# A change to a kernel

A Trainium2 kernel in raw Bass. Each change is traced through the code before it is run; then its result is given, and at the end why.

## The inputs

From the reference program:

~~~python
kernel_name = 'mk_decoder_preln_d1_seqx_r4_5aa9d0'
~~~

The reference program's inputs, by name, type and shape:

~~~text
x: float32 [8, 100, 256]
ctx_1024: float32 [8, 361, 256]
L0_attn_Wq: float32 [256, 256]
L0_attn_bq: float32 [256]
L0_attn_Wk: float32 [256, 256]
L0_attn_bk: float32 [256]
L0_attn_Wv: float32 [256, 256]
L0_attn_bv: float32 [256]
L0_attn_Wo: float32 [256, 256]
L0_attn_bo: float32 [256]
L0_attn_token_positions: int32 [512]
L0_xattn_W: float32 [256, 256]
L0_xattn_b: float32 [256]
L0_ffn_Wg: float32 [256, 8]
L0_ffn_W1: float32 [8, 256, 512]
L0_ffn_W2: float32 [8, 512, 256]
~~~

## The kernel

This version passes the check below. Parts that the changes do not touch are left out, as marked.

~~~python
import concourse.bass as bass
from concourse import mybir
from concourse.alu_op_type import AluOpType as ALU
from contextlib import ExitStack
B, S, D = 8, 100, 256
H, DK = 16, 16
M = 361
E, F = 8, 512
KC = D // 128
FC = F // 128
MC = [128, 128, M - 256]
CAP = B * S // E
EPS = 1e-5
QKW = 2 * D
# ... lines 15 to 20 stand in the diff
ROUNDS = (CAP + 7) // 8
SLOT = 128
NT = (B * S + E * (SLOT - 1)) // SLOT
CODED = 5
HOME = 2 * KC * F
NL = (B * S + SLOT - 1) // SLOT
R16 = 0
RA, RB = 64, 72
RSP = 80
RTOT, RLOW = 144, 208
RCW = 272
def decoder_layer(nc, x, ctx_t, ctx_n, wqkv_t, wo_t, biases, bv_cols, rope, w_x, b_x, wg, w1, w2,
                  router_const, tie_order, before, steps, out):
    fp32, bf16, fp16 = mybir.dt.float32, mybir.dt.bfloat16, mybir.dt.float16
    ACT = mybir.ActivationFunctionType
    AX = mybir.AxisListType
    stack = ExitStack()
    with stack:
        def sb(name, shape, dt=fp32):
            return stack.enter_context(nc.sbuf_tensor(name, shape, dt))
        def pb(name, shape):
            return stack.enter_context(nc.psum_tensor(name, shape, fp32))
        def sem(name):
            return stack.enter_context(nc.semaphore(name))
# ... lines 45 to 62 left out
        idf = sb("idf", [128, 128])
        rc = sb("rc", [64, RCW])
        bef_sb = sb("bef_sb", [S, 2 * S + B + SLOT])
        bef = bef_sb[:, 0:2 * S].rearrange("p (k s) -> p k s", k=2)
        stp = sb("stp", [S, NL + NT])
# ... lines 68 to 89 left out
        t2 = sb("t2", [S, QKW])
# ... lines 91 to 118 left out
        lg = sb("lg", [S, B, E])
        lmax = sb("lmax", [S, B])
        lgm = sb("lgm", [S, B, E])
        lge = sb("lge", [S, B, E])
        lsum = sb("lsum", [S, B])
        lrec = sb("lrec", [S, B])
        prob = sb("prob", [S, E, B])
        pTr = sb("pTr", [64, S])
        half = pT[:].rearrange("p h s -> p (h s)")[0:40, 0:4 * S]
        top = sb("top", [40, 8 * ROUNDS])
        joined = sb("joined", [8, CAP])
        thr8 = sb("thr8", [8, 1])
# ... lines 131 to 138 stand in the diff
            "p (e f) b -> p e f b", e=E) for i in (1, 2, 3))
        fours = pl[:, 4:6].rearrange("p h s -> p (h s)").rearrange("p (e f b) -> p e f b", e=E, b=B)
        twos = pl[:, 6:7].rearrange("p h s -> p (h s)").rearrange("p (e f b) -> p e f b", e=E, b=B)
        befb = pl[:, 1:3].rearrange("p h s -> p (h s)")[:, 0:2 * S].bitcast(bf16).rearrange("p (k s) -> p k s", k=2)
        def by_e(at, n=E):
            return t2[:, at:at + n * B].rearrange("p (e b) -> p e b", b=B)
        place_of, key, msk = by_e(0), by_e(64), by_e(128)
        chosen, chosen4, chosen2 = by_e(192), by_e(256, 4), by_e(288, 2)
        best = sb("best", [S, B])
# ... lines 148 to 158 stand in the diff
        in_tile = qk[:, 168:168 + B * NT].rearrange("p (b t) -> p b t", b=B)
        who = sb("who", [S, B, NT], fp16)
        gate_parts = sb("gate_parts", [S, B, 3], bf16)
        gate_rest = [sb(f"gate_rest{n}", [S, B]) for n in range(2)]
        gate_in = qk[:, 0:B * 3 * NT // 2].bitcast(bf16).rearrange("p (b n t) -> p b n t", b=B, n=3)
        row_out = sb("row_out", [SLOT, NT], int32)
        row_in = sb("row_in", [SLOT, NT], int32)
        gate = sb("gate", [SLOT, NT])
        past = qk[0:1, 280:280 + NT * E].rearrange("p (t e) -> p t e", t=NT)
        eidf = sb("eidf", [1, NT])
        code = [sb(f"code{n}", [1, NT - CODED + 1]) for n in range(CODED - 2)]
        codes = sb("codes", [1, NT - CODED + 1], mybir.dt.int32)
# ... lines 171 to 185 left out
        rows = [old_ctx_n[:, t * DX:(t + 1) * DX] for t in range(NT)]
        z3 = [old_ctx_n[:, NT * DX + t * D:NT * DX + (t + 1) * D] for t in range(2)]
        table = nc.dram_tensor("table", (B * S, DX), fp32)[:]
        out_rows = out.rearrange("b s d -> (b s) d")
        pair = [pb(f"pair{i}", [128, 2, 512]) for i in range(4)]
        bank = [pair[i // 2][:, i % 2, :] for i in range(8)]
        ld = {n: sem("ld_" + n) for n in
              ("x0", "x", "wqkv", "rope", "bias", "wo", "wx", "ctx0", "ctx1", "ctx2", "ctx3", "rc")}
# ... lines 194 to 213 left out
        pl_made = [sem("pl_made_a"), sem("pl_made_b")]
        av_made = [sem("av_made_a"), sem("av_made_b")]
        rec_made, o_ready = sem("rec_made"), sem("o_ready")
        oT_made, oT_kept = sem("oT_made"), sem("oT_kept")
        y_made, x1_ready = sem("y_made"), sem("x1_ready")
        z2_ready, z2T_made, z2T_kept = sem("z2_ready"), sem("z2T_made"), sem("z2T_kept")
        g_made, g_kept, c_kept = sem("g_made"), sem("g_kept"), sem("c_kept")
        a_made, mx_step, nb_ready = sem("a_made"), sem("mx_step"), sem("nb_ready")
        p2_ready, p2T_made, p2T_kept = sem("p2_ready"), sem("p2T_made"), sem("p2T_kept")
        r2_made, al_made, x2_ready = sem("r2_made"), sem("al_made"), sem("x2_ready")
# ... lines 224 to 230 stand in the diff
            sem(n) for n in ("prob_ready", "probT_kept", "top_ready", "thr8_ready", "counts_ready", "sel_ready"))
        hot_ready, ranks_made = sem("hot_ready"), sem("ranks_made")
        key_ready, gate_step, parts_ready = sem("key_ready"), sem("gate_step"), sem("parts_ready")
        lanes_made = sem("lanes_made")
        lane_ready, gates_ready = sem("lane_ready"), sem("gates_ready")
        rows_made, gates_made, rows_ready = sem("rows_made"), sem("gates_made"), sem("rows_ready")
        gathered = [sem(f"gathered{t}") for t in range(NT)]
        out_done = sem("out_done")
        xT_made, xh_made, xl_made = sem("xT_made"), sem("xh_made"), sem("xl_made")
        h_made, h_kept, hh_made, hl_made = sem("h_made"), sem("h_kept"), sem("hh_made"), sem("hl_made")
# ... lines 241 to 251 left out
        def tile_pipeline(step):
            for i in range(NT + LAG2):
                step(*[i - lag if 0 <= i - lag < NT else None for lag in (0, 1, LAG2)])
# ... lines 255 to 257 left out
        def half_of(a):
            return slice(8 * a, 8 * a + 8)
# ... lines 260 to 263 left out
        def _(sp):
# ... lines 265 to 283 left out
            def context_loaded(n):
                some = slice(2 * n, 2 * n + 2)
# ... lines 286 to 290 left out
            def constants_loaded():
                sp.dma_start(rc[:], router_const).then_inc(ld["rc"], 16)
                sp.dma_start(tie[:], tie_order.partition_broadcast(S)).then_inc(ld["rc"], 16)
                sp.dma_start(bef_sb[:], before).then_inc(ld["rc"], 16)
                sp.dma_start(stp[:], steps.partition_broadcast(S)).then_inc(ld["rc"], 16)
# ... lines 296 to 305 left out
            def rows_stored(b):
                sp.wait_ge(x2_ready, b + 1)
                sp.wait_ge(rstd_made[2], b + 1)
                sp.dma_start(table[b * S:(b + 1) * S, :], xs_rows[:, b, :]).then_inc(x2_stored, 16)
# ... lines 310 to 321 left out
            for t in range(NT):
# ... lines 323 to 330 left out
        def angles(n):
            return rope_sb[:, n].unsqueeze(2).to_broadcast([S, 2, H, DK])
# ... lines 333 to 335 left out
        def _(pool):
            nc.gpsimd.memset(eps[:], EPS).then_inc(pool_set, 1)
            nc.gpsimd.memset(mhalf[:], -0.5).then_inc(pool_set, 1)
            nc.gpsimd.memset(idf[:], 1.0).then_inc(mask_step, 1)
# ... lines 340 to 342 left out
            nc.gpsimd.affine_select(idf[:], idf[:], [[-1, 128]], ALU.is_equal, 0.0, base=0, channel_multiplier=1
# ... lines 344 to 373 left out
            def deviation(k, b, done):
# ... lines 375 to 380 left out
                nc.gpsimd.tensor_scalar(nmr[k][:], mv[k][:, 0:1], rstd[k][:], -1.0, ALU.mult, ALU.mult
# ... lines 382 to 386 left out
            def deviation3(b):
# ... lines 388 to 393 left out
                nc.gpsimd.tensor_scalar(xs_rows[:, b, D:D + 1], mv[2][:, 0:1], xs_rows[:, b, D + 1:D + 2], -1.0, ALU.mult,
                                        ALU.mult).then_inc(rstd_made[2], 1)
# ... lines 396 to 412 left out
            def pool_constants():
                pool.wait_ge(mask_step, 3)
                nc.gpsimd.affine_select(idm[0:S], idm[0:S], [[-1, 128]], ALU.is_equal, 0.0, base=0,
                                        channel_multiplier=1).then_inc(masks_made, 1)
                nc.gpsimd.affine_select(causb[:], causb[:], [[0, 4], [-1, S]], ALU.is_ge, -1e9, base=0,
                                        channel_multiplier=1).then_inc(masks_made, 1)
            def pool_fillers():
# ... lines 420 to 423 left out
                for c in range(KC):
                    nc.gpsimd.tensor_copy(bxw[:, c], bx[:, c:c + 1].to_broadcast([128, S])).then_inc(pool_set, 1)
                for c in range(KC):
                    nc.gpsimd.tensor_copy(bvw[:, c], bv[:, c:c + 1].to_broadcast([128, S])).then_inc(pool_set, 1)
                nc.gpsimd.memset(mrow[0:S], 0.0).then_inc(mask_step, 1)
                pool.wait_ge(mask_step, 4)
                nc.gpsimd.affine_select(mrow[0:S], mrow[0:S], [[0, H], [1, S]], ALU.is_ge, -1e9, base=0,
# ... lines 431 to 449 left out
            attentions(step)
            pool.wait_ge(ld["rc"], 64)
            pool.wait_ge(lg_kept, B)
            nc.gpsimd.tensor_copy(lanes, bef_sb[:, 2 * S + B:]).then_inc(lane_ready, 1)
            nc.gpsimd.tensor_copy(befb, bef).then_inc(lane_ready, 1)
            for e in range(E):
                last = nc.gpsimd.memset(upper[:, e, 0:e + 1], 0.0)
                if e < E - 1:
                    nc.gpsimd.memset(upper[:, e, e + 1:], 1.0)
# ... lines 459 to 465 stand in the diff
            pool.wait_ge(gate_step, 3)
            nc.gpsimd.tensor_add(fours, apart_by[:, :, 0:4], apart_by[:, :, 4:8]).then_inc(gate_step, 1)
            pool.wait_ge(gate_step, 4)
            nc.gpsimd.tensor_add(twos, fours[:, :, 0:2], fours[:, :, 2:4]).then_inc(gate_step, 1)
            pool.wait_ge(gate_step, 5)
# ... lines 471 to 476 stand in the diff
            nc.gpsimd.tensor_add(chosen4, chosen[:, 0:4], chosen[:, 4:8]).then_inc(gate_step, 1)
            pool.wait_ge(gate_step, 8)
            nc.gpsimd.tensor_add(chosen2, chosen4[:, 0:2], chosen4[:, 2:4]).then_inc(gate_step, 1)
            pool.wait_ge(gate_step, 9)
            nc.gpsimd.tensor_add(gate_of[:], chosen2[:, 0], chosen2[:, 1]).then_inc(gate_step, 1)
            pool.wait_ge(rows_ready, 1)
            nc.gpsimd.tensor_tensor(who[:], in_tile[:], bef_sb[:, 2 * S:2 * S + B].unsqueeze(2).to_broadcast([S, B, NT]),
                                    ALU.mult).then_inc(lane_ready, 1)
            left = gate_of
            pool.wait_ge(gate_step, 10)
            for n in range(3):
                nc.gpsimd.tensor_copy(gate_parts[:, :, n], left[:]).then_inc(gate_step if n < 2 else parts_ready, 1)
                if n < 2:
                    pool.wait_ge(gate_step, 2 * n + 11)
# ... lines 491 to 497 stand in the diff
                                             ).then_inc(gathered[t], 16)
            for t in range(GATHERS):
                rows_gathered(t)
            for t in range(NT):
                if t + GATHERS < NT:
                    rows_gathered(t + GATHERS)
                pool.wait_ge(out_ready, t + 1)
                nc.gpsimd.indirect_dma_start(out_rows, bass.IndirectOffsetOnAxis(row_out[:, t:t + 1], 0),
                                             rows[t][:, 0:D], None,
                                             bounds_check=B * S - 1, oob_is_err=False).then_inc(out_done, 16)
            pool.wait_ge(out_done, 16 * NT)
        @block.scalar
        def _(act):
            act.wait_ge(ident_made, 1)
            nc.scalar.copy(idh[:], idf[0:S, 0:S]).then_inc(masks_cast, 1)
# ... lines 513 to 529 left out
            def high(b, k, read):
                act.wait_ge(qk_ready, 2 * b + k + 1)
                at_least(act, read, b)
                nc.scalar.copy(st[:, k, :, 0:2 + k:1 + k, :],
                               qk[:, k * D:(k + 1) * D].rearrange("p (h o d) -> p h o d", h=H, o=1
                                                                  ).to_broadcast([S, H, 2, DK])).then_inc(hi_ready[k], 1)
# ... lines 536 to 555 left out
            def exp_a(b):
                act.wait_ge(s2_made[0], b + 1)
                at_least(act, pl_made[0], b)
                nc.scalar.activation(in_pairs(pT, 0), columns(pair[1]), ACT.Exp)
            def exp_high_a(b):
                at_least(act, av_made[0], b)
                nc.scalar.activation(in_pairs(ph, 0), columns(pair[1]), ACT.Exp).then_inc(ph_made_a, 1)
            def exp_b(b):
                act.wait_ge(s2_made[1], b + 1)
                at_least(act, pl_made[1], b)
                nc.scalar.activation(in_pairs(pT, 1), columns(pair[2]), ACT.Exp)
            def exp_high_b(b):
                at_least(act, av_made[1], b)
                nc.scalar.activation(in_pairs(ph, 1), columns(pair[2]), ACT.Exp).then_inc(ph_made_b, 1)
# ... lines 570 to 581 left out
                    act.wait_ge(m_kept, 2)
                for c in range(KC):
                    nc.scalar.activation(gT[:, c], bank[4][:, c * S:(c + 1) * S], ACT.Identity,
                                         bias=wb[:, c:c + 1]).then_inc(g_kept, 1)
            def exp2(b):
                act.wait_ge(nb_ready, b + 1)
                at_least(act, p2T_made, b)
                at_least(act, r2_made, b)
                nc.scalar.activation(p2[:], bank[6][0:S, 0:M], ACT.Exp, bias=nb[:], accum_out=l2[:]).then_inc(p2_ready, 1)
            def x2T_copied(b):
# ... lines 592 to 597 stand in the diff
            def w2_high(b):
                act.wait_ge(w_in[1], 16 * (b + 1))
                nc.scalar.copy(w2h[:, b].rearrange("p k f -> p (k f)"), w2_in[:]).then_inc(w_high[1], 1)
            def step(on):
                turn(on, 6, exp2)
                turn(on, 2, v_high)
                turn(on, 2, qT_copied)
                turn(on, 4, w1_high)
                turn(on, 4, oT_copied)
                turn(on, 5, g_copied)
                turn(on, 2, kT_copied)
                turn(on, 3, exp_a)
                turn(on, 0, norm1)
                turn(on, 3, exp_high_a)
                turn(on, 1, q_high)
# ... lines 613 to 618 stand in the diff
                turn(on, 2, w2_high)
# ... lines 620 to 627 stand in the diff
            nc.scalar.copy(pTr[:], bank[0][0:64, 0:S]).then_inc(to_half, 1)
            def step(a, b, c):
                if a is not None:
                    act.wait_ge(xT_made, a + 1)
                    at_least(act, h_made, a - 1)
                    nc.scalar.copy(xh[a % 2].rearrange("p c s -> p (c s)"), bank[0][:, 0:KC * SLOT]).then_inc(xh_made, 1)
                if b is not None:
                    act.wait_ge(h_made, b + 1)
                    at_least(act, hl_made, b - 1)
                    nc.scalar.activation(h[b % 2], bank[1 + b % 2], ACT.Gelu).then_inc(h_kept, 1)
# ... lines 638 to 643 left out
        def _(dve):
# ... lines 645 to 661 left out
            def biases_turned():
                dve.wait_ge(ld["rope"], 16)
                dve.wait_ge(ld["bias"], 16)
                nc.vector.tensor_tensor(by_heads(rb[:]), by_heads(bias[:, 0:QKW]), angles(0), ALU.mult)
                for j in range(2):
                    last = nc.vector.tensor_tensor(by_heads(rb2)[:, :, :, j::2], by_heads(bias[:, 0:QKW])[:, :, :, 1 - j::2],
                                                   angles(1)[:, :, :, j::2], ALU.mult)
                last.then_inc(rb_step, 1)
                dve.wait_ge(rb_step, 1)
                nc.vector.tensor_tensor(rb[:], rb[:], rb2, ALU.add).then_inc(rb_step, 1)
# ... lines 672 to 674 left out
            def v_low(b):
                dve.wait_ge(vh_made, b + 1)
                nc.vector.tensor_tensor(vl[:, b % 2, :, 0:DK], bank[2][0:S, 0:D].rearrange("p (h d) -> p h d", h=H),
                                        vh[:, b % 2, :, 0:DK], ALU.subtract).then_inc(vl_made, 1)
            def rope_cos(b):
# ... lines 680 to 683 left out
                nc.vector.tensor_tensor(by_heads(t1[:]), by_heads(bank[1][0:S, 0:QKW]), angles(0), ALU.mult)
            def rope_sin(b):
                q = bank[1][0:S, 0:QKW]
                for j in range(2):
                    last = nc.vector.tensor_tensor(by_heads(t2[:])[:, :, :, j::2], by_heads(q)[:, :, :, 1 - j::2],
                                                   angles(1)[:, :, :, j::2], ALU.mult)
                last.then_inc(rope_step, 1)
            def rope_sum(b):
                dve.wait_ge(rope_step, b + 1)
                nc.vector.tensor_tensor(t1[:], t1[:], t2[:], ALU.add).then_inc(rope_made, 1)
            def heads_max(b, a, held):
                dve.wait_ge(s1_made[a], b + 1)
                at_least(dve, np_ready, b)
                return nc.vector.tensor_reduce(nmax[:, half_of(a)].rearrange("p (i n) -> p i n", i=2),
                                               held[0:S, :, 0:4 * S].rearrange("p i (n s) -> p i n s", n=4),
                                               AX.X, ALU.max, negate=True)
# ... lines 700 to 714 left out
            def reciprocals(b):
                dve.wait_ge(av_made[1], b + 1)
                nc.vector.reciprocal(rec[:], bank[0][0:S, 0:H * VW].rearrange("p (n d) -> p n d", n=H)[:, :, DK]
                                     ).then_inc(rec_made, 1)
            def heads_scaled(b):
                dve.wait_ge(rec_made, b + 1)
                at_least(dve, oT_made, b)
                nc.vector.tensor_tensor(o[:].rearrange("p (n d) -> p n d", n=H),
                                        bank[0][0:S, 0:H * VW].rearrange("p (n d) -> p n d", n=H)[:, :, 0:DK],
                                        rec[:].unsqueeze(2).to_broadcast([S, H, DK]), ALU.mult).then_inc(o_ready, 1)
            def x1(b):
                dve.wait_ge(y_made, b + 1)
                dve.wait_ge(xb_ready, b + 1)
                nc.vector.tensor_tensor(xs[:, b, :], bank[0][0:S, 0:D], xs[:, b, :], ALU.add).then_inc(x1_ready, 1)
# ... lines 729 to 731 left out
            def c_of_z2(b):
                dve.wait_ge(g_made, b + 1)
                dve.wait_ge(g_kept, 2 * b + 2)
                nc.vector.tensor_tensor(cq[:], bank[4][0:S, 2 * S:2 * S + 1], bb[:], ALU.add).then_inc(c_kept, 1)
            def row_max(b):
                dve.wait_ge(a_made, b + 1)
                nc.vector.tensor_reduce(mx1[:], bank[6][0:S, 0:M], AX.X, ALU.max, negate=True).then_inc(mx_step, 1)
            def negated(b):
# ... lines 740 to 742 left out
                nc.vector.tensor_scalar(nb[:], mx1[:], cq[:], cq[:], ALU.subtract, ALU.add).then_inc(nb_ready, 1)
            def reciprocal2(b):
                dve.wait_ge(p2_ready, b + 1)
                at_least(dve, x2_ready, b)
                nc.vector.reciprocal(r2[:], l2[:]).then_inc(r2_made, 1)
            def x2(b):
                dve.wait_ge(r2_made, b + 1)
                dve.wait_ge(al_made, b + 1)
                nc.vector.scalar_tensor_tensor(xs[:, b, :], bank[1][0:S, 0:D], r2[:], xs[:, b, :],
                                               ALU.mult, ALU.add).then_inc(x2_ready, 1)
# ... lines 753 to 755 left out
            def logits_kept(b):
                dve.wait_ge(lg_made, b + 1)
                dve.wait_ge(rstd_made[2], b + 1)
                nc.vector.tensor_scalar(lg[:, b, :], bank[7][0:S, 0:E], xs_rows[:, b, D + 1:D + 2], None, ALU.mult).then_inc(lg_kept, 1)
            def m_copied():
                dve.wait_ge(m_made, 1)
                nc.vector.tensor_copy(mx[:].rearrange("p c d -> p (c d)"), bank[6]).then_inc(m_kept, 1)
            def b_copied():
                dve.wait_ge(m_made, 2)
                nc.vector.tensor_copy(wb[:], bank[5][:, 0:KC])
                nc.vector.tensor_tensor(wg_sb[:], wg_sb[:], bank[5][:, 16:16 + E].unsqueeze(1).to_broadcast([128, KC, E]),
                                        ALU.subtract)
# ... lines 768 to 773 stand in the diff
                turn(on, 4, reciprocals)
                if on(3) == 0:
                    b_copied()
                turn(on, 4, heads_scaled)
                turn(on, 2, v_low)
                turn(on, 6, reciprocal2)
                if on(2) == 0:
                    m_copied()
                turn(on, 1, rope_cos)
                turn(on, 1, rope_sin)
                turn(on, 1, rope_sum)
                turn(on, 6, p2T_copied)
                turn(on, 5, c_of_z2)
                turn(on, 4, x1)
# ... lines 788 to 793 stand in the diff
                turn(on, 5, row_max)
                turn(on, 5, negated)
# ... lines 796 to 820 stand in the diff
                link(nc.vector.max(top[:, 8 * r:8 * r + 8], left))
                if r < ROUNDS - 1:
                    link(nc.vector.match_replace(half, top[:, 8 * r:8 * r + 8], left, -1.0))
                    left = half
            nc.vector.engine_nop().then_inc(to_top, 1)
# ... lines 826 to 842 stand in the diff
            dve.wait_ge(key_ready, 1)
            link(nc.vector.scalar_tensor_tensor(msk, selv, 16.0, key, ALU.mult, ALU.add))
            link(nc.vector.tensor_reduce(best[:], by_b(msk), AX.X, ALU.max))
            nc.vector.tensor_tensor(hot, msk, over_e(best[:]), ALU.is_equal).then_inc(hot_ready, 1)
            dve.wait_ge(ranks_made, 1)
            tot, ahead = (bank[5 + k][0:S, 0:E * B].rearrange("p (e b) -> p e b", e=E) for k in range(2))
            link(nc.vector.tensor_reduce(load_e[:], tot, AX.X, ALU.add))
            link(nc.vector.tensor_tensor(fills[:], load_e[:].unsqueeze(2).to_broadcast([S, E, NL]),
                                         stp[:, 0:NL].unsqueeze(1).to_broadcast([S, E, NL]), ALU.is_gt))
            dve.wait_ge(lane_ready, 3)
            link(nc.vector.tensor_reduce(tiles_of[:, 1:E + 1], fills[:], AX.X, ALU.add))
            link(nc.vector.tensor_tensor_scan(upto, one_row[:, 0:E + 1], tiles_of, 0.0, ALU.mult, ALU.add))
            dve.wait_ge(ranks_made, 2)
# ... lines 856 to 871 stand in the diff
                                    ).then_inc(rows_ready, 1)
            link(nc.vector.tensor_scalar(row_out[:], found, float(B * S), None, ALU.add))
            link(nc.vector.tensor_tensor(past[:], end_e[0:1, :].unsqueeze(1).to_broadcast([1, NT, E]),
                                         stp[0:1, NL:NL + NT].unsqueeze(2).to_broadcast([1, NT, E]), ALU.is_le))
            link(nc.vector.tensor_reduce(eidf[:], past[:], AX.X, ALU.add))
            link(nc.vector.tensor_scalar(eidf[:], eidf[:], float(E - 1), None, ALU.min))
            W = NT - CODED + 1
            high = eidf[:, CODED - 1:CODED - 1 + W]
            for n in range(CODED - 2):
                at = CODED - 2 - n
                link(nc.vector.scalar_tensor_tensor(code[n][:], high, float(E), eidf[:, at:at + W], ALU.mult, ALU.add))
                high = code[n][:]
            nc.vector.scalar_tensor_tensor(codes[:], high, float(E), eidf[:, 0:W], ALU.mult, ALU.add
                                           ).then_inc(rows_ready, 1)
            dve.wait_ge(parts_ready, 1)
            nc.vector.tensor_tensor(gate_in[:], in_tile[:].unsqueeze(2).to_broadcast([S, B, 3, NT]),
                                    gate_parts[:].unsqueeze(3).to_broadcast([S, B, 3, NT]), ALU.mult
                                    ).then_inc(gates_ready, 1)
# ... lines 890 to 896 stand in the diff
            norm3(0)
            def step(a, b, c):
                if a is not None and a + 1 < NT:
                    norm3(a + 1)
                if a is not None:
                    dve.wait_ge(xh_made, a + 1)
                    nc.vector.tensor_tensor(xl[a % 2].rearrange("p c s -> p (c s)"), bank[0][:, 0:KC * SLOT],
                                            xh[a % 2].rearrange("p c s -> p (c s)"), ALU.subtract).then_inc(xl_made, 1)
                if b is not None:
                    dve.wait_ge(hh_made, b + 1)
                    nc.vector.tensor_tensor(h_parts[b % TURNS][:, F:], h[b % 2], h_parts[b % TURNS][:, 0:F], ALU.subtract
                                            ).then_inc(hl_made, 1)
                if c is not None:
                    dve.wait_ge(f_made, c + 1)
                    nc.vector.scalar_tensor_tensor(rows[c][:, 0:D], bank[3 + c % 2][:, 0:D], gate[:, c:c + 1],
                                                   rows[c][:, 0:D], ALU.mult, ALU.add).then_inc(out_ready, 1)
            tile_pipeline(step)
        @block.tensor
        def _(pe):
            mm = nc.tensor.matmul
# ... lines 917 to 922 left out
            def kept_busy(held, n):
                for _ in range(n):
                    mm(held[:, 0:112], idf[:], idf[:, 0:112], start=True, stop=True)
            def transposed(held, src):
                for c in range(KC):
                    last = nc.tensor.transpose(held[:, c * S:(c + 1) * S], src[:, c * 128:(c + 1) * 128], idf[0:S, 0:S])
# ... lines 929 to 933 left out
            def q_and_k(b):
# ... lines 935 to 938 left out
                for c in range(KC):
                    last = mm(bank[1][0:S, 0:QKW], z1T[:, c], wqkv[:, c, 0:QKW], start=(c == 0), stop=(c == KC - 1))
                last.then_inc(qk_made, 1)
            def values(b):
                vacated(b, (ph_made_a, 1, -2), (vl_made, 1, -1))
                for c in range(KC):
                    last = mm(bank[2][0:S, 0:D], z1T[:, c], wqkv[:, c, QKW:], start=(c == 0), stop=(c == KC - 1))
# ... lines 946 to 963 left out
            def products(b, a, held, left, right, masks):
                for i in range(2):
                    mm(held[:, i, 0:4 * S], *masks(i), start=True, stop=False)
                for j in range(4):
                    for i in range(2):
                        r = slice(64 * i, 64 * i + 3 * DK)
                        last = mm(held[:, i, j * S:(j + 1) * S], left[r, b % 2, 4 * a + j, :], right[r, b % 2, 4 * a + j, 0:S],
# ... lines 971 to 978 left out
            def scores_a(b):
                vacated(b, (kT_kept, 1, 0), (p2_ready, 1, -4), (max_made_a, 1, -1))
                vacated(b, (oT_kept, 1, -2), (lg_kept, 1, -6), (x2T_kept, 1, -6), (max_made_a, 1, -1))
# ... lines 982 to 1010 left out
            def heads(b, a):
                pe.wait_ge(pl_made[a], b + 1)
                for n in range(8 * a, 8 * a + 8):
                    h = head(n)
                    for p, w in ((ph, vh), (ph, vl), (pl, vh)):
                        last = mm(bank[0][:, n * VW:(n + 1) * VW], p[:, n, :], w[:, b % 2, h, :],
# ... lines 1017 to 1024 left out
            def o_transposed(b):
                pe.wait_ge(o_ready, b + 1)
                vacated(b, (lg_kept, 1, -4), (x2T_kept, 1, -4), (max_made_a, 1, 1), (oT_kept, 1, -1))
                transposed(bank[7], o).then_inc(oT_made, 1)
            def projected(b):
# ... lines 1030 to 1033 left out
                for c in range(KC):
                    last = mm(bank[0][0:S, 0:D], oT[:, c], wo[:, c], start=(c == 0), stop=(c == KC - 1))
                last.then_inc(y_made, 1)
            def set_up_m():
                pe.wait_ge(ld["wx"], 64)
                for c in range(KC):
                    for k in range(KC):
                        last = mm(bank[6][:, c * D:(c + 1) * D], wx[:, k, 128 * c:128 * c + 128], wx[:, k, :],
                                  start=(k == 0), stop=(k == KC - 1))
                last.then_inc(m_made, 1)
            def set_up_b():
                pe.wait_ge(pool_set, 8)
                pe.wait_ge(ld["wo"], 16)
                for c in range(KC):
                    for k in range(KC):
                        mm(bank[5][:, c:c + 1], wx[:, k, 128 * c:128 * c + 128], bx[:, k:k + 1],
                           start=(k == 0), stop=(k == KC - 1))
                for k in range(KC):
                    mm(bank[5][:, 16:16 + E], means[:], wg_sb[:, k], start=(k == 0), stop=(k == KC - 1))
                for k in range(KC):
                    mm(bank[5][0:S, KC:KC + 1], bxw[:, k], bx[:, k:k + 1], start=(k == 0), stop=(k == KC - 1))
                for k in range(KC):
                    last = mm(bank[5][0:S, D:2 * D], bvw[:, k], wo[:, k], start=(k == 0), stop=(k == KC - 1))
# ... lines 1057 to 1063 left out
            def g_of_z2(b):
# ... lines 1065 to 1068 left out
                for j in range(KC):
                    for c in range(KC):
                        mm(bank[4][:, j * S:(j + 1) * S], mx[:, c, 128 * j:128 * j + 128], z2T[:, c],
                           start=(c == 0), stop=(c == KC - 1))
                for c in range(KC):
                    last = mm(bank[4][0:S, 2 * S:2 * S + 1], z2T[:, c], wb[:, c:c + 1], start=(c == 0), stop=(c == KC - 1))
                last.then_inc(g_made, 1)
            def alignment(b):
# ... lines 1077 to 1082 left out
                for c in range(KC):
                    last = mm(bank[6][0:S, 0:M], gT[:, c], ctxT[:, b, c, :], start=(c == 0), stop=(c == KC - 1))
                last.then_inc(a_made, 1)
            def p2_transposed(b):
# ... lines 1087 to 1090 left out
                for c in range(3):
                    last = nc.tensor.transpose(bank[5][0:MC[c], c * S:(c + 1) * S], p2[:, c * 128:c * 128 + MC[c]],
                                               idf[0:S, 0:S])
                last.then_inc(p2T_made, 1)
            def aligned(b):
                pe.wait_ge(p2T_kept, 2 * b + 2)
                vacated(b, (max_made_b, 1, 4), (rope_step, 1, 5), (x2_ready, 1, -1))
                for c in range(3):
                    last = mm(bank[1][0:S, 0:D], p2T[0:MC[c], c], ctxN[0:MC[c], b, c, :], start=(c == 0), stop=(c == 2))
                last.then_inc(al_made, 1)
            def x2_transposed(b):
                pe.wait_ge(x2_ready, b + 1)
                vacated(b, (max_made_a, 1, 5), (oT_kept, 1, 3), (lg_kept, 1, -1), (x2T_kept, 1, -1))
                transposed(bank[7], xs[:, b, :]).then_inc(x2T_made, 1)
            def logits(b):
# ... lines 1106 to 1108 left out
                vacated(b, (x2T_kept, 1, 0), (max_made_a, 1, 5), (oT_kept, 1, 3), (lg_kept, 1, -1))
                for c in range(KC):
                    last = mm(bank[7][0:S, 0:E], x2T[:, c], wg_sb[:, c], start=(c == 0), stop=(c == KC - 1))
                last.then_inc(lg_made, 1)
            def step(on):
# ... lines 1114 to 1126 left out
                if on(1) == 0:
                    set_up_m()
                turn(on, 3, heads_b)
                turn(on, 1, q_transposed)
                turn(on, 0, q_and_k)
                turn(on, 4, g_of_z2)
                turn(on, 3, o_transposed)
                turn(on, 1, k_transposed)
                turn(on, 5, p2_transposed)
                turn(on, 2, columns_a)
# ... lines 1137 to 1148 stand in the diff
            pe.wait_ge(to_top, 1)
            mm(bank[2][0:8, 0:CAP], idf[32:40, 32:40], top[32:40, 0:CAP], start=True, stop=True).then_inc(top_made, 1)
# ... lines 1151 to 1157 stand in the diff
            nc.tensor.transpose(bank[4][0:S, 0:64], sel[:], idf[0:64, 0:64]).then_inc(sel_made, 1)
            pe.wait_ge(hot_ready, 1)
            pe.wait_ge(lg_kept, B)
            pe.wait_ge(lane_ready, 2)
            mm(bank[5][0:S, 0:E * B], befb[:, 1], hot.rearrange("p e b -> p (e b)"), start=True, stop=True
               ).then_inc(ranks_made, 1)
            ahead = bank[6][0:S, 0:E * B].rearrange("p (e b) -> p e b", e=E)
            mm(ahead, befb[:, 0], hot, start=True, stop=False)
            for d in range(1, B):
                last = mm(ahead[:, :, d:], befb[:, 1], hot[:, :, 0:B - d], start=False, stop=(d == B - 1))
            last.then_inc(ranks_made, 1)
# ... lines 1169 to 1175 stand in the diff
            pe.wait_ge(gates_ready, 1)
            for b in range(B):
                last = mm(bank[7][:, 0:3 * NT], in_lane[:, b, :], gate_in[:, b].rearrange("p n t -> p (n t)"),
                          start=(b == 0), stop=(b == B - 1))
            last.then_inc(gates_made, 1)
            pe.wait_ge(w_low[0], 2 * E)
            pe.wait_ge(w_low[1], 2 * E)
            pe.wait_ge(rows_ready, 3)
            home = {}
            def chunk(w, t, at, width):
                return w[:, bass.ds(home[t] + 2 * at, 2 * width)].bitcast(fp16)
# ... lines 1187 to 1190 left out
            def step(a, b, c):
                if a is not None:
                    pe.wait_ge(z3_made, a + 1)
                    at_least(pe, xl_made, a)
                    for n in range(KC):
                        last = nc.tensor.transpose(bank[0][:, n * SLOT:(n + 1) * SLOT],
                                                   z3[a % 2][:, n * 128:(n + 1) * 128], idf[:])
                    last.then_inc(xT_made, 1)
                if b is not None:
                    if b % (CODED - 1) == 0 and b + CODED <= NT or b == NT - 1:
                        experts(min(b, NT - CODED))
                    pe.wait_ge(xl_made, b + 1)
                    at_least(pe, h_kept, b - 1)
                    for n in range(KC):
                        for xp, wp in ((xh, w1hb), (xh, w1lb), (xl, w1hb)):
                            last = mm(bank[1 + b % 2], xp[b % 2][:, n], chunk(wp, b, n * F, F),
                                      start=(n == 0 and xp is xh and wp is w1hb), stop=(n == KC - 1 and xp is xl))
                    last.then_inc(h_made, 1)
                if c is not None:
                    pe.wait_ge(turn_made[c % TURNS], 16 * (c // TURNS + 1))
                    at_least(pe, out_ready, c - 1)
                    for f in range(FC):
                        for low, wp in ((0, w2hb), (0, w2lb), (FC, w2hb)):
                            last = mm(bank[3 + c % 2][:, 0:D], turned[c % len(turned)][:, low + f], chunk(wp, c, f * D, D),
# ... lines 1215 to 1217 left out
def shape_constants():
    import numpy as np
    pos = np.arange(S, dtype=np.float32)[:, None]
    inv = (np.float32(1.0) / np.float32(10000.0) ** (np.arange(0, DK, 2, dtype=np.float32) / np.float32(DK)))
    ang = (pos * inv.astype(np.float32)).astype(np.float32)
# ... lines 1223 to 1225 left out
    for k, table in enumerate((cos, sin)):
        rope[:, k, 0] = table * DK ** -0.5
        rope[:, k, 1] = table
    rc = np.zeros((64, RCW), np.float32)
    for e in range(E):
        for b in range(B):
            k = e * B + b
            rc[k, R16 + 16 * (b % 4) + 2 * e + b // 4] = 1
            rc[e, RSP + k] = 1
            rc[k, RTOT + e * B:RTOT + (e + 1) * B] = -1
            rc[k, RLOW + k + 1:RLOW + (e + 1) * B] = -1
        rc[2 * e, RA + e] = 1
        rc[2 * e + 1, RB + e] = 1
    return {"rope": rope, "router_const": rc,
            "tie_order": np.arange(E, 0, -1, dtype=np.float32),
            "before": np.concatenate([np.triu(np.ones((S, S), np.float32), 1), np.ones((S, S), np.float32),
                                      np.arange(B * S, dtype=np.float32).reshape(B, S).T - B * S,
                                      np.tile(np.arange(SLOT, dtype=np.float32), (S, 1))], axis=1),
            "steps": np.concatenate([SLOT * np.arange(NL), np.arange(NT)]).astype(np.float32)}
def kernel(**inputs):
# ... lines 1246 to 1252 left out
    data = {
# ... lines 1254 to 1267 left out
        "before": None, "steps": None,
# ... lines 1269 to 1280 left out
~~~

## The check

Each version is built for the chip and then run in the instruction-level simulator with its race detector on. The run must end, and the outputs must be finite and agree with the reference within bounds. A version can fail by a data race, a semaphore race, a deadlock, NaN or inf, wrong values, a read of memory that it has not written, or a refusal by the build. The simulator fills memory that was never written with NaN and refuses most reads of bytes that still belong to an earlier tile.

## Change 1, to the kernel above

~~~diff
--- before.py
+++ after.py
@@ -15,6 +15,7 @@
 LAGS = 7
 DX = D + 2
 LAG2 = 4
+SOON, LATE = slice(0, 6), slice(6, 8)
 TURNS = 3
 GATHERS = 11
 VW = DK + 1
@@ -131,8 +132,8 @@
         gt = t1[0:64, 0 * S:1 * S]
         eq = t1[0:64, 1 * S:2 * S]
         cum = t1[0:64, 2 * S:3 * S]
-        ngt = sb("ngt", [64, 1])
-        room = sb("room", [64, 1])
+        tied8 = sb("tied8", [8, CAP])
+        ntied8 = sb("ntied8", [8, 1])
         tied = t1[0:64, 3 * S:4 * S]
         sel = t1[0:64, 4 * S:5 * S]
         above, apart_by, upper = (pl[:, 4 * i:4 * i + 4].rearrange("p h (k b) -> p (h k) b", b=B).rearrange(
@@ -148,11 +149,12 @@
         gate_of = sb("wmax", [S, B])
         hot = t2[:, 304:336].bitcast(bf16).rearrange("p (e b) -> p e b", e=E)
         upto, place, mine = t2[:, 336:345], by_e(352), by_e(416)
-        tiles_of, mine_sum = t2[:, 480:489], t2[:, 496:504]
+        tiles_of = t2[:, 480:489]
         load_e = sb("load_e", [S, E])
         fills = sb("fills", [S, E, NL])
         end_e = upto[:, 1:E + 1]
         int32 = mybir.dt.int32
+        first_row = sb("first_row", [128, 1], int32)
         pos, lane, tile = (sb(n, [S, B], int32) for n in ("pos", "lane", "tile"))
         lanes = pl[:, 0]
         in_lane = ph[:, 0:B]
@@ -224,7 +226,7 @@
         x2T_made, x2T_kept, x2_stored = sem("x2T_made"), sem("x2T_kept"), sem("x2_stored")
         z3_made = sem("z3_made")
         lg_made, lg_kept = sem("lg_made"), sem("lg_kept")
-        route_step, lge_ready = sem("route_step"), sem("lge_ready")
+        route_step, lge_ready, first_set = sem("route_step"), sem("lge_ready"), sem("first_set")
         above_made, half_made, top_made, thr_made, room_made, sel_made = (
             sem(n) for n in ("above_made", "half_made", "top_made", "thr_made", "room_made", "sel_made"))
         to_probT, to_half, to_top, to_thr, to_room, to_sel = (
@@ -459,7 +461,7 @@
             last.then_inc(gate_step, 1)
             nc.gpsimd.memset(tiles_of, 0.0).then_inc(lane_ready, 1)
             pool.wait_ge(gate_step, 1)
-            pool.wait_ge(above_made, 1)
+            pool.wait_ge(above_made, 2)
             nc.gpsimd.tensor_tensor(above, above, upper, ALU.mult).then_inc(gate_step, 1)
             pool.wait_ge(gate_step, 2)
             nc.gpsimd.tensor_sub(apart_by, above, above.rearrange("p e f b -> p f e b")).then_inc(gate_step, 1)
@@ -471,6 +473,12 @@
             nc.gpsimd.tensor_add(place_of, twos[:, :, 0], twos[:, :, 1]).then_inc(gate_step, 1)
             pool.wait_ge(gate_step, 6)
             nc.gpsimd.tensor_sub(key, place_of, tie[:].unsqueeze(2).to_broadcast([S, E, B])).then_inc(key_ready, 1)
+            pool.wait_ge(x2_stored, 16 * B)
+            pool.wait_ge(gate_step, 6)
+            nc.gpsimd.memset(first_row[:], 0).then_inc(first_set, 1)
+            pool.wait_ge(first_set, 1)
+            nc.gpsimd.indirect_dma_start(rows[NT - 1], None, table, bass.IndirectOffsetOnAxis(first_row[:, 0:1], 0)
+                                         ).then_inc(gathered[NT - 1], 16)
             pool.wait_ge(hot_ready, 1)
             nc.gpsimd.tensor_tensor(chosen, prob[:], hot, ALU.mult).then_inc(gate_step, 1)
             pool.wait_ge(gate_step, 7)
@@ -491,7 +499,7 @@
                     nc.gpsimd.tensor_sub(gate_rest[n][:], left[:], gate_parts[:, :, n]).then_inc(gate_step, 1)
                     pool.wait_ge(gate_step, 2 * n + 12)
                     left = gate_rest[n]
-            pool.wait_ge(x2_stored, 16 * B)
+            pool.wait_ge(gathered[NT - 1], 16)
             pool.wait_ge(rows_ready, 2)
             def rows_gathered(t):
                 nc.gpsimd.indirect_dma_start(rows[t], None, table, bass.IndirectOffsetOnAxis(row_in[:, t:t + 1], 0)
@@ -592,6 +600,9 @@
                 act.wait_ge(x2T_made, b + 1)
                 at_least(act, lg_made, b)
                 nc.scalar.copy(x2T[:].rearrange("p c s -> p (c s)"), bank[7][:, 0:KC * S]).then_inc(x2T_kept, 1)
+            def exponentials(g, ready):
+                act.wait_ge(route_step, ready)
+                nc.scalar.activation(lge[:, g], lgm[:, g], ACT.Exp).then_inc(lge_ready, 1)
             def w1_high(b):
                 act.wait_ge(w_in[0], 16 * (b + 1))
                 nc.scalar.copy(w1h[:, b].rearrange("p k f -> p (k f)"), w1_in[:]).then_inc(w_high[0], 1)
@@ -613,6 +624,8 @@
                 turn(on, 3, exp_b)
                 turn(on, 3, exp_high_b)
                 turn(on, 7, x2T_copied)
+                if on(7) == B - 2:
+                    exponentials(SOON, 2)
                 turn(on, 4, norm2)
                 turn(on, 0, z1T_copied)
                 turn(on, 1, k_high)
@@ -620,8 +633,7 @@
                 turn(on, 4, z2T_copied)
                 turn(on, 2, maxima_copied)
             attentions(step)
-            act.wait_ge(route_step, 2)
-            nc.scalar.activation(lge[:], lgm[:], ACT.Exp).then_inc(lge_ready, 1)
+            exponentials(LATE, 6)
             act.wait_ge(pads_set, 8)
             nc.scalar.activation(vh[:, 0, 0, 0:1], vl[:, 0, 0, DK:VW], ACT.Gelu)
             act.wait_ge(half_made, 2)
@@ -768,6 +780,28 @@
                 nc.vector.tensor_copy(bb[:], bank[5][0:S, KC:KC + 1])
                 nc.vector.tensor_tensor(bias[:, 2 * D:], bias[:, 2 * D:], bank[5][0:S, D:2 * D], ALU.add
                                         ).then_inc(m_kept, 1)
+            steps = [0]
+            def link(ins):
+                steps[0] += 1
+                ins.then_inc(route_step, 1)
+                dve.wait_ge(route_step, steps[0])
+            def off_maximum(g, made):
+                n = g.stop - g.start
+                dve.wait_ge(lg_kept, g.stop)
+                link(nc.vector.tensor_reduce(lmax[:, g], lg[:, g], AX.X, ALU.max))
+                link(nc.vector.tensor_tensor(lgm[:, g], lg[:, g], lmax[:, g].unsqueeze(2).to_broadcast([S, n, E]),
+                                             ALU.subtract))
+            def probabilities(g, made):
+                n = g.stop - g.start
+                dve.wait_ge(lge_ready, made)
+                link(nc.vector.tensor_reduce(lsum[:, g], lge[:, g], AX.X, ALU.add))
+                link(nc.vector.reciprocal(lrec[:, g], lsum[:, g]))
+                nc.vector.tensor_tensor(prob[:, :, g], lge[:, g].rearrange("p b e -> p e b"),
+                                        lrec[:, g].unsqueeze(1).to_broadcast([S, E, n]), ALU.mult).then_inc(to_probT, 1)
+                dve.wait_ge(to_probT, made)
+                nc.vector.tensor_tensor(above[..., g], prob[:, :, g].unsqueeze(2).to_broadcast([S, E, E, n]),
+                                        prob[:, :, g].unsqueeze(1).to_broadcast([S, E, E, n]), ALU.is_ge
+                                        ).then_inc(above_made, 1)
             pads()
             def step(on):
                 turn(on, 0, stats1)
@@ -788,6 +822,10 @@
                 turn(on, 4, stats2)
                 turn(on, 2, max_a)
                 turn(on, 7, stats3)
+                if on(7) == B - 2:
+                    off_maximum(SOON, 1)
+                if on(7) == B - 1:
+                    probabilities(SOON, 1)
                 turn(on, 2, max_b)
                 turn(on, 3, p_low_a)
                 turn(on, 3, p_low_b)
@@ -796,25 +834,11 @@
                 turn(on, 6, x2)
                 turn(on, 7, logits_kept)
             attentions(step)
-            steps = [0]
-            def link(ins):
-                steps[0] += 1
-                ins.then_inc(route_step, 1)
-                dve.wait_ge(route_step, steps[0])
             def over_e(ap):
                 return ap.unsqueeze(1).to_broadcast([S, E, B])
             by_b = lambda t: t[:].rearrange("p e b -> p b e")
-            dve.wait_ge(lg_kept, B)
-            link(nc.vector.tensor_reduce(lmax[:], lg[:], AX.X, ALU.max))
-            link(nc.vector.tensor_tensor(lgm[:], lg[:], lmax[:].unsqueeze(2).to_broadcast([S, B, E]), ALU.subtract))
-            dve.wait_ge(lge_ready, 1)
-            link(nc.vector.tensor_reduce(lsum[:], lge[:], AX.X, ALU.add))
-            link(nc.vector.reciprocal(lrec[:], lsum[:]))
-            nc.vector.tensor_tensor(prob[:], lge[:].rearrange("p b e -> p e b"), over_e(lrec[:]),
-                                    ALU.mult).then_inc(to_probT, 1)
-            dve.wait_ge(to_probT, 1)
-            nc.vector.tensor_tensor(above, prob[:].unsqueeze(2).to_broadcast([S, E, E, B]),
-                                    prob[:].unsqueeze(1).to_broadcast([S, E, E, B]), ALU.is_ge).then_inc(above_made, 1)
+            off_maximum(LATE, 2)
+            probabilities(LATE, 2)
             dve.wait_ge(half_made, 1)
             left = bank[1][0:40, 0:4 * S]
             for r in range(ROUNDS):
@@ -826,17 +850,18 @@
             dve.wait_ge(top_made, 1)
             link(nc.vector.tensor_tensor(joined[:], bank[2][0:8, 0:CAP][:, ::-1], top[0:8, 0:CAP], ALU.max))
             nc.vector.tensor_reduce(thr8[:], joined[:], AX.X, ALU.min).then_inc(to_thr, 1)
+            dve.wait_ge(to_thr, 1)
+            link(nc.vector.tensor_scalar(tied8[:], joined[:], thr8[:], None, ALU.is_equal))
+            link(nc.vector.tensor_reduce(ntied8[:], tied8[:], AX.X, ALU.add))
             dve.wait_ge(to_half, 1)
             dve.wait_ge(thr_made, 1)
             thr = bank[3][0:64, 0:1]
-            link(nc.vector.tensor_scalar(gt[:], pTr[:], thr, None, ALU.is_gt))
-            link(nc.vector.tensor_reduce(ngt[:], gt[:], AX.X, ALU.add))
             link(nc.vector.tensor_scalar(eq[:], pTr[:], thr, None, ALU.is_equal))
             nc.vector.tensor_tensor_scan(cum[:], ones[:], eq[:], 0.0, ALU.mult, ALU.add).then_inc(to_room, 1)
+            link(nc.vector.tensor_scalar(gt[:], pTr[:], thr, None, ALU.is_gt))
             dve.wait_ge(to_room, 1)
             dve.wait_ge(room_made, 1)
-            link(nc.vector.tensor_scalar(room[:], bank[3][0:64, 2:3], float(CAP), None, ALU.add))
-            link(nc.vector.scalar_tensor_tensor(tied[:], cum[:], room[:], eq[:], ALU.is_le, ALU.mult))
+            link(nc.vector.scalar_tensor_tensor(tied[:], cum[:], bank[3][0:64, 2:3], eq[:], ALU.is_le, ALU.mult))
             nc.vector.tensor_tensor(sel[:], tied[:], gt[:], ALU.max).then_inc(to_sel, 1)
             dve.wait_ge(sel_made, 1)
             selv = bank[4][0:S, 0:64].rearrange("p (e b) -> p e b", e=E)
@@ -856,16 +881,17 @@
             link(nc.vector.scalar_tensor_tensor(place, upto[:, 0:E].unsqueeze(2).to_broadcast([S, E, B]), float(SLOT),
                                                 ahead, ALU.mult, ALU.add))
             link(nc.vector.tensor_tensor(mine, place, hot, ALU.mult))
-            link(nc.vector.tensor_reduce(mine_sum, by_b(mine), AX.X, ALU.add))
-            link(nc.vector.tensor_copy(pos[:], mine_sum))
+            link(nc.vector.tensor_reduce(pos[:], by_b(mine), AX.X, ALU.add))
             link(nc.vector.tensor_scalar(tile[:], pos[:], 7, None, ALU.arith_shift_right))
             nc.vector.tensor_tensor(in_tile[:], tile[:].unsqueeze(2).to_broadcast([S, B, NT]),
                                     stp[:, NL:NL + NT].unsqueeze(1).to_broadcast([S, B, NT]), ALU.is_equal
                                     ).then_inc(rows_ready, 1)
             link(nc.vector.tensor_scalar(lane[:], pos[:], SLOT - 1, None, ALU.bitwise_and))
-            for b in range(B):
-                nc.vector.tensor_tensor(in_lane[:, b, :], lanes, lane[:, b:b + 1].to_broadcast([S, SLOT]),
-                                        ALU.is_equal).then_inc(lanes_made, 1)
+            for a in range(2):
+                four = slice(4 * a, 4 * a + 4)
+                nc.vector.tensor_tensor(in_lane[:, four, :], lanes.unsqueeze(1).to_broadcast([S, 4, SLOT]),
+                                        lane[:, four].unsqueeze(2).to_broadcast([S, 4, SLOT]), ALU.is_equal
+                                        ).then_inc(lanes_made, 1)
             dve.wait_ge(rows_made, 1)
             found = bank[4][:, 0:NT]
             nc.vector.tensor_scalar(row_in[:], found, float(B * S), float(B * S - 1), ALU.add, ALU.min
@@ -890,7 +916,7 @@
             dve.wait_ge(gates_made, 1)
             link(nc.vector.tensor_reduce(gate[:], bank[7][:, 0:3 * NT].rearrange("p (n t) -> p t n", n=3), AX.X, ALU.add))
             def norm3(t):
-                dve.wait_ge(gathered[t], 16)
+                dve.wait_ge(gathered[t], 16 if t < NT - 1 else 32)
                 at_least(dve, xT_made, t - 1)
                 nc.vector.tensor_scalar(z3[t % 2], rows[t][:, 0:D], rows[t][:, D + 1:D + 2], rows[t][:, D:D + 1],
                                         ALU.mult, ALU.add).then_inc(z3_made, 1)
@@ -1137,12 +1163,14 @@
                 turn(on, 3, projected)
                 turn(on, 1, scores_a)
             attentions(step)
-            pe.wait_ge(to_probT, 1)
-            for j in range(4):
-                for i in range(2):
-                    last = mm(bank[1][32 * i:32 * i + 8, j * S:(j + 1) * S], prob[:, :, 4 * i + j], idf[0:S, 0:S],
-                              start=True, stop=True)
-            last.then_inc(half_made, 1)
+            def probT(g, made):
+                pe.wait_ge(to_probT, made)
+                for b in range(g.start, g.stop):
+                    last = mm(bank[1][32 * (b // 4):32 * (b // 4) + 8, b % 4 * S:(b % 4 + 1) * S], prob[:, :, b],
+                              idf[0:S, 0:S], start=True, stop=True)
+                return last
+            probT(SOON, 1)
+            probT(LATE, 2).then_inc(half_made, 1)
             nc.tensor.transpose(bank[0][0:64, 0:S], prob[:].rearrange("p e b -> p (e b)"), idf[0:S, 0:S]
                                 ).then_inc(half_made, 1)
             pe.wait_ge(ld["rc"], 64)
@@ -1151,7 +1179,7 @@
             pe.wait_ge(to_thr, 1)
             mm(bank[3][0:64, 0:1], rc[0:8, RSP:RSP + 64], thr8[:], start=True, stop=True).then_inc(thr_made, 1)
             pe.wait_ge(to_room, 1)
-            mm(bank[3][0:64, 2:3], rc[:, RTOT:RTOT + 64], ngt[:], start=True, stop=False)
+            mm(bank[3][0:64, 2:3], rc[0:8, RSP:RSP + 64], ntied8[:], start=True, stop=False)
             mm(bank[3][0:64, 2:3], rc[:, RLOW:RLOW + 64], cum[:, S - 1:S], start=False, stop=True
                ).then_inc(room_made, 1)
             pe.wait_ge(to_sel, 1)
@@ -1169,7 +1197,7 @@
             kept_busy(bank[0], 6)
             pe.wait_ge(lane_ready, 4)
             for b in range(B):
-                pe.wait_ge(lanes_made, b + 1)
+                pe.wait_ge(lanes_made, b // 4 + 1)
                 last = mm(bank[4][:, 0:NT], in_lane[:, b, :], who[:, b, :], start=(b == 0), stop=(b == B - 1))
             last.then_inc(rows_made, 1)
             kept_busy(bank[0], 5)
~~~

### Trace

**Step 1. Inventory, in diff order.**
- `SOON` = 0:6 and `LATE` = 6:8 split the batch for the router softmax.
- `ngt`, `room` go; `tied8` [8,100] and `ntied8` [8,1] come.
- `mine_sum` goes; `first_row` [128,1] int32 comes; semaphore `first_set` comes.
- Pool: waits `above_made` 2; new early gather into `rows[NT-1]`; the `x2_stored` wait moves up, and `gathered[NT-1]` 16 is waited instead.
- ACT: `exponentials` in two parts, on `route_step` 2 and 6.
- DVE: `link`, `off_maximum`, `probabilities` move into the pipeline; `to_probT` and `above_made` reach 2.
- DVE: `tied8`/`ntied8` are added; `gt` moves behind the scan that increments `to_room`; `tied` reads `bank[3][0:64, 2:3]` directly.
- DVE: reduce straight into int32 `pos`; `in_lane` built by 2 instructions instead of 8.
- `norm3` waits 32 for the last tile.
- PE: `probT` in two parts on bank 1; the room matmul uses `rc[0:8, RSP:...]` and `ntied8`; `lanes_made` waits become `b // 4 + 1`.

**Step 2. Are the route_step numbers right?** `off_maximum(SOON)` makes 1 and 2; ACT waits 2. `probabilities(SOON)` makes 3 and 4. `off_maximum(LATE)` makes 5 and 6; ACT waits 6. `probabilities(LATE)` makes 7 and 8. All increments come from DVE, each followed by its own wait. `lge_ready` is 1, then 2, matching `made`. The counts agree.

**Step 3. Can the pipeline deadlock?** With LAGS = 7, `on(7) == 6` is trip 13 and `on(7) == 7` is trip 14. On trip 13 DVE waits `lg_kept` 6; `logits_kept(5)` ran on trip 12 on the same queue. ACT on trip 13 waits `route_step` 2 after `exp2(7)` and `x2T_copied(6)`; the DVE work before `off_maximum` needs `exp2(7)`, already issued ahead on ACT. On trip 14 DVE waits `lge_ready` 1, issued by ACT on trip 13. No cycle is visible in the printed lines.

**Step 4. Does the early `above` write hit live probabilities in `pl`?** `above` is `pl[:, 4:8]`, written on trip 14. The last heads product is `heads(7, 1)`, and DVE's `reciprocals(7)` on trip 11 waits `av_made[1]` 8. PE completes matmuls in order, so earlier reads of `pl` are finished too. Pool's `wait_ge(above_made, 2)` covers both parts. `above[..., g]` has three free dims [8,8,6], then [8,8,2], within a three-dim pattern.

**Step 5. probT on bank 1.** For b = 0..3 the output is partitions 0:8 at columns 0, 100, 200, 300; for b = 4..7 it is partitions 32:40. `x2(7)` read bank 1 on trip 13, before the first `to_probT` increment on the same DVE, whose links wait for completion in between. `half_made` 1 comes from the LATE part. DVE reads bank 1 only after that.

**Step 6. The early gather.** NT = 1816 // 128 = 14, so the target is `rows[13]`. `x2_stored` 128 implies every `x2_ready`, hence every `aligned` read of the old context is finished. `first_row` is memset, then `first_set` 1 is waited. The increment 16 is waited before `rows_gathered(13)`, issued at t = 2, raises it to 32; `norm3(13)` waits 32. Nothing overlaps. The body of SP's loop, in lines 323 to 330, is left out.

**Step 7. Is the new room value equal to the old?** `joined[e]` is the expert's top 100, from the elementwise max of one sorted list and the other reversed. The number equal to the minimum is 100 minus the number above it. `rc[e, RSP + k] = 1` for k = 8e+b spreads it over the 64 rows, so the matmul gives CAP minus the total, and RLOW subtracts earlier ties as before. The constant `CAP` is no longer needed. `ntied8` is linked before the scan, so `to_room` covers it. Values hold.

**Step 8. What does moving `gt` do to bank 3?** The order on DVE is now:
`nc.vector.tensor_tensor_scan(cum[:], ...).then_inc(to_room, 1)`
`link(nc.vector.tensor_scalar(gt[:], pTr[:], thr, None, ALU.is_gt))`
`dve.wait_ge(to_room, 1)` and `dve.wait_ge(room_made, 1)`.
The scalar operand is `thr = bank[3][0:64, 0:1]`, so `gt` reads PSUM bank 3, partitions 0 to 63.

PE does `pe.wait_ge(to_room, 1)` and then `mm(bank[3][0:64, 2:3], rc[0:8, RSP:RSP + 64], ntied8[:], start=True, stop=False)`, which writes bank 3, partitions 0 to 63.

Question: does anything hold PE until `gt` has read? The only gate is `to_room`, raised when the scan completes, and `gt` is issued after the scan. The link's `route_step` increment is waited by DVE alone. PE's next wait, `to_sel`, comes after both matmuls. So a TensorE write and a VectorE read of one bank and the same quadrants are unordered, and both are released at about the scan's end. Before the change `gt` was linked ahead of the scan, so PE could not start until it had finished.

Question: do the different columns (0 and 2) save it? The Trainium skill, on its PSUM page, states that TensorE writing and VectorE reading one bank and quadrant at once raises a collision even at disjoint columns, and that a reader can get wrong data. The kernel elsewhere respects this: `c_of_z2` waits `g_kept` at 2b+2, though it reads a different column of bank 4 than ACT copies. The suspicion stands.

**Step 9. Direct PSUM scalar in `tied`.** It waits `room_made` 1 from the closing matmul, and PE touches bank 3 no further until the expert products, which come behind its wait for `to_sel`. The operands are `cum`, `eq` in SBUF plus a PSUM pointer scalar; only the tensor inputs count toward the one-PSUM-tensor limit.

**Step 10. Lanes and `pos`.** `in_lane[:, four, :]` takes [100,4,128] operands; `lanes_made` reaches 1 after b = 0..3 and 2 after b = 4..7, as PE waits. `pos` receives small integer sums from fp32 `mine`, exact below 2^24. Whether the builder objects to an int32 output of an add reduction is not stated by the Trainium skill; this remains a lesser risk of refusal. SBUF growth is about 400 bytes per partition, and the total cannot be formed.

**Step 11. Weighing.** The counters, the early softmax, the gather and the tie arithmetic hold. The fault is `gt` reading `thr` from bank 3 while the room matmul, released by the earlier `to_room`, writes that bank. It is unordered on every schedule. The forecast is a race on PSUM bank 3, with a build refusal over the int32 reduction as the smaller alternative.

Verdict before the run: it fails with a data race (chance of passing: 14 in 100).

### Result

The version was refused by the build.

~~~text
ValueError: Not accumulating in float32! This might be a precision bug. Fix or silence `with nc.allow_low_precision(reason=...):`
  line 1306, in kernel: decoder_layer(nc, *args, out)
  line 655, in decoder_layer: @block.vector
  line 884, in _: link(nc.vector.tensor_reduce(pos[:], by_b(mine), AX.X, ALU.add))
~~~

## Trying a fix

The build stops at `link(nc.vector.tensor_reduce(pos[:], by_b(mine), AX.X, ALU.add))`: an add reduction that does not accumulate in float32. `pos` is declared `int32`, and change 1 removed the float32 `mine_sum` and the `tensor_copy` that converted it. Step 10 named this as its lesser risk. The repair can supply a float32 sum and a separate conversion; `t2[:, 496:504]` is still free. The other printed add reductions write float32. Behind the refusal stands the fault of step 8: `gt` reads `thr` in bank 3 after the scan has raised `to_room`, which lets PE write that bank. Linking `gt` ahead of the scan makes `to_room` cover it, while the new tie counting stays.

~~~diff
--- before.py
+++ after.py
@@ -150,5 +150,5 @@
         hot = t2[:, 304:336].bitcast(bf16).rearrange("p (e b) -> p e b", e=E)
         upto, place, mine = t2[:, 336:345], by_e(352), by_e(416)
-        tiles_of = t2[:, 480:489]
+        tiles_of, mine_sum = t2[:, 480:489], t2[:, 496:504]
         load_e = sb("load_e", [S, E])
         fills = sb("fills", [S, E, NL])
@@ -858,6 +858,6 @@
             thr = bank[3][0:64, 0:1]
             link(nc.vector.tensor_scalar(eq[:], pTr[:], thr, None, ALU.is_equal))
+            link(nc.vector.tensor_scalar(gt[:], pTr[:], thr, None, ALU.is_gt))
             nc.vector.tensor_tensor_scan(cum[:], ones[:], eq[:], 0.0, ALU.mult, ALU.add).then_inc(to_room, 1)
-            link(nc.vector.tensor_scalar(gt[:], pTr[:], thr, None, ALU.is_gt))
             dve.wait_ge(to_room, 1)
             dve.wait_ge(room_made, 1)
@@ -882,5 +882,6 @@
                                                 ahead, ALU.mult, ALU.add))
             link(nc.vector.tensor_tensor(mine, place, hot, ALU.mult))
-            link(nc.vector.tensor_reduce(pos[:], by_b(mine), AX.X, ALU.add))
+            link(nc.vector.tensor_reduce(mine_sum, by_b(mine), AX.X, ALU.add))
+            link(nc.vector.tensor_copy(pos[:], mine_sum))
             link(nc.vector.tensor_scalar(tile[:], pos[:], 7, None, ALU.arith_shift_right))
             nc.vector.tensor_tensor(in_tile[:], tile[:].unsqueeze(2).to_broadcast([S, B, NT]),
~~~

The reduction now writes float32 and the copy makes the integers, as in the passing kernel. `gt` has finished before `to_room` rises, so PE cannot write bank 3 during its read. The extra link comes after the last `route_step` count that ACT waits for, 6, and `mine_sum` takes no new space. The remaining risk lies in parts that never ran: the early gather into `rows[13]`, the reuse of `pl` and bank 1, and the left-out lines. A pass is likelier than not. Chance of passing: 72 in 100.

The patched version passed the check.

The run confirms that the patched version builds and passes; it was not run on a chip. The patch cures the refusal, since the sum now has a float32 output. The move of `gt` was not tested alone, so the conflict on bank 3 rests on the code. It keeps the new tie counting and gives up the overlap of `gt` with the room matmuls. Room matmuls in another bank, with the read in `tied` moved along, would keep that overlap.

## Why change 1 failed

The rule that decides the case comes from the message: the builder refuses an add reduction whose output is not float32, unless the code explicitly allows low precision. It goes by the declared dtype, not by the values. Each sum here is a row position below 14 × 128 = 1792, far under 2^24, so the numbers were not at risk. Before the change a slice of `t2`, float32 by the default of `sb`, took the sum and protected the line.

On a chip. The build refuses this version, so no program exists and nothing reaches a chip.

The trace in hindsight. Step 10 reached the deciding line but misjudged the odds: "this remains a lesser risk of refusal". The dtype of `pos` and the removed float32 pair could both be seen before the run.

Step 11 then ranked a run-time race first, though a refusal by the build precedes every run.

Step 8's conflict stands by the printed lines: nothing holds PE off bank 3 while the late `gt` reads it. That order was never run, so no message confirms it. The patched version links `gt` ahead of the scan, as the passing kernel did. The `route_step` counts of step 2 and the gather counts of step 6 hold on recount.

To carry over. When a change drops an fp32 intermediate and lets an add reduction write its result directly, check the output's declared dtype against the builder's accumulation check. Rank such a refusal ahead of any race, since the build comes first.
